# Self-attention scores as 32-row matmuls on the unmasked rotated queries, with the masked query copies removed

A Trainium2 kernel in raw Bass, reviewed for correctness before it was run.

## The reference

~~~python
import numpy as np
import jax
import jax.numpy as jnp
def _softmax(x, axis=-1):
    return jax.nn.softmax(x, axis=axis)
def _gelu(x):
    return jax.nn.gelu(x, approximate=True)
def _silu(x):
    return jax.nn.silu(x)
def _sigmoid(x):
    return jax.nn.sigmoid(x)
def _layernorm(x, axis=-1, eps=1e-05):
    m = jnp.mean(x, axis=axis, keepdims=True)
    v = jnp.var(x, axis=axis, keepdims=True)
    return (x - m) / jnp.sqrt(v + eps)
def _scatter_add(tgt, idx, src, axis=0):
    return tgt.at[idx].add(src)
def _segment_sum(src, seg, n):
    return jax.ops.segment_sum(src, seg, n)
kernel_name = 'mk_decoder_preln_d1_seqx_r8_847838'
def setup_inputs(seed: int=0):
    np.random.seed(seed)
    _w = jnp.asarray
    def _rec_inputs():
        import jax
        import jax.numpy as jnp
        _rk = jax.random.key(seed)
        x = -0.0003929 + 0.9999 * jax.random.normal(jax.random.fold_in(_rk, 1), (32, 56, 128), jnp.float32)
        _lenS = 56 - jax.random.randint(jax.random.fold_in(_rk, 7), (32,), 0, max(1, 56 // 4) + 1, jnp.int32)
        _lenS2 = 1500 - jax.random.randint(jax.random.fold_in(_rk, 8), (32,), 0, max(1, 1500 // 4) + 1, jnp.int32)
        _ctx_1024P = jax.random.normal(jax.random.fold_in(_rk, 11), (32, 16, 128), jnp.float32)
        _ctx_1024c = jax.random.dirichlet(jax.random.fold_in(_rk, 511), 0.3 * jnp.ones((16,), jnp.float32), (32, 1500))
        _ctx_1024t = jnp.einsum('bsk,bkd->bsd', _ctx_1024c, _ctx_1024P)
        _ctx_1024t = _ctx_1024t * jax.lax.rsqrt(jnp.mean(jnp.square(_ctx_1024t)) + 1e-12) * 0.953939
        ctx_1024 = 2.81802e-05 + 1.00001 * (_ctx_1024t + 0.3 * jax.random.normal(jax.random.fold_in(_rk, 611), (32, 1500, 128), jnp.float32))
        return (x, ctx_1024)
    x, ctx_1024 = _rec_inputs()
    def _L0_attn_setup():
        import jax, jax.numpy as jnp
        import numpy as np
        NHEAD = 16
        def _rope_cos_sin(T, D, dtype):
            inv_freq = 1.0 / 10000.0 ** (jnp.arange(0, D, 2, dtype=jnp.float32) / D)
            freqs = jnp.arange(T, dtype=jnp.float32)[:, None] * inv_freq[None, :]
            return (jnp.cos(freqs).astype(dtype), jnp.sin(freqs).astype(dtype))
        def _apply_rope(x, cos, sin):
            x1, x2 = (x[..., ::2], x[..., 1::2])
            return jnp.concatenate([x1 * cos - x2 * sin, x1 * sin + x2 * cos], axis=-1)
        key = jax.random.key(seed)
        k1, k2, k3, k4 = jax.random.split(key, 4)
        B, T, C = (2, 256, 128)
        s = 1.0 / np.sqrt(C)
        x = jax.random.normal(k1, (B, T, C), jnp.float32)
        w_qkv = jax.random.normal(k2, (3 * C, C), jnp.float32) * s
        w_proj = jax.random.normal(k3, (C, C), jnp.float32) * s
        b_proj = jax.random.normal(k4, (C,), jnp.float32) * 0.01
        return {'x': x, 'w_qkv': w_qkv, 'w_proj': w_proj, 'b_proj': b_proj}
    _L0_attn_all = _L0_attn_setup()
    _L0_attn_in = {k: v for k, v in _L0_attn_all.items() if k in ('w_qkv', 'w_proj', 'b_proj')}
    del _L0_attn_all
    def _L0_xattn_setup():
        import jax, jax.numpy as jnp
        import numpy as np
        DIM = 128
        V_DIM = 128
        NUM_HEADS = 8
        SCALE = (DIM // NUM_HEADS) ** (-0.5)
        key = jax.random.key(seed)
        ks = jax.random.split(key, 8)
        B, N, M = (4, 512, 512)
        s = 0.02
        return {'xq': jax.random.normal(ks[0], (B, N, DIM), jnp.float32), 'xk': jax.random.normal(ks[1], (B, M, DIM), jnp.float32), 'xv': jax.random.normal(ks[2], (B, M, V_DIM), jnp.float32), 'wq': jax.random.normal(ks[3], (DIM, DIM), jnp.float32) * s, 'wk': jax.random.normal(ks[4], (DIM, DIM), jnp.float32) * s, 'wv': jax.random.normal(ks[5], (V_DIM, V_DIM), jnp.float32) * s, 'w_proj': jax.random.normal(ks[6], (V_DIM, DIM), jnp.float32) * s, 'b_proj': jax.random.normal(ks[7], (DIM,), jnp.float32) * s}
    _L0_xattn_all = _L0_xattn_setup()
    _L0_xattn_in = {k: v for k, v in _L0_xattn_all.items() if k in ('wq', 'wk', 'wv', 'w_proj', 'b_proj')}
    del _L0_xattn_all
    def _L0_ffn_setup():
        import jax, jax.numpy as jnp
        import numpy as np
        B, S, H = (2, 128, 128)
        KD, NH, K = (128, 8, 8)
        NE = 8192
        NK = 32
        EPS = 1e-05
        key = jax.random.key(seed)
        ks = jax.random.split(key, 5)
        inputs = jax.random.normal(ks[0], (B, S, H), jnp.float32)
        bn_gamma = jnp.ones((H,), jnp.float32)
        bn_beta = jnp.zeros((H,), jnp.float32)
        w_q = jax.random.normal(ks[1], (2 * NH * KD, H), jnp.float32) * (1.0 / np.sqrt(H))
        keys_p = jax.random.normal(ks[2], (NH, NK, 2, KD), jnp.float32) * 0.02
        lim = float(np.sqrt(6.0 / (NE + H)))
        down = jax.random.uniform(ks[3], (NE, H), jnp.float32, -lim, lim)
        up = jax.random.uniform(ks[4], (NE, H), jnp.float32, -lim, lim)
        return {'inputs': inputs, 'bn_gamma': bn_gamma, 'bn_beta': bn_beta, 'w_q': w_q, 'keys_p': keys_p, 'down': down, 'up': up}
    _L0_ffn_all = _L0_ffn_setup()
    _L0_ffn_in = {k: v for k, v in _L0_ffn_all.items() if k in ('bn_gamma', 'bn_beta', 'w_q', 'keys_p', 'down', 'up')}
    del _L0_ffn_all
    return {'x': x, 'ctx_1024': ctx_1024, 'L0_attn_w_qkv': _L0_attn_in['w_qkv'], 'L0_attn_w_proj': _L0_attn_in['w_proj'], 'L0_attn_b_proj': _L0_attn_in['b_proj'], 'L0_xattn_wq': _L0_xattn_in['wq'], 'L0_xattn_wk': _L0_xattn_in['wk'], 'L0_xattn_wv': _L0_xattn_in['wv'], 'L0_xattn_w_proj': _L0_xattn_in['w_proj'], 'L0_xattn_b_proj': _L0_xattn_in['b_proj'], 'L0_ffn_bn_gamma': _L0_ffn_in['bn_gamma'], 'L0_ffn_bn_beta': _L0_ffn_in['bn_beta'], 'L0_ffn_w_q': _L0_ffn_in['w_q'], 'L0_ffn_keys_p': _L0_ffn_in['keys_p'], 'L0_ffn_down': _L0_ffn_in['down'], 'L0_ffn_up': _L0_ffn_in['up']}
def reference(x, ctx_1024, L0_attn_w_qkv, L0_attn_w_proj, L0_attn_b_proj, L0_xattn_wq, L0_xattn_wk, L0_xattn_wv, L0_xattn_w_proj, L0_xattn_b_proj, L0_ffn_bn_gamma, L0_ffn_bn_beta, L0_ffn_w_q, L0_ffn_keys_p, L0_ffn_down, L0_ffn_up):
    import jax
    import jax.numpy as jnp
    def _L0_attn_ref(x, w_qkv, w_proj, b_proj):
        import jax, jax.numpy as jnp
        import numpy as np
        NHEAD = 16
        def _rope_cos_sin(T, D, dtype):
            inv_freq = 1.0 / 10000.0 ** (jnp.arange(0, D, 2, dtype=jnp.float32) / D)
            freqs = jnp.arange(T, dtype=jnp.float32)[:, None] * inv_freq[None, :]
            return (jnp.cos(freqs).astype(dtype), jnp.sin(freqs).astype(dtype))
        def _apply_rope(x, cos, sin):
            x1, x2 = (x[..., ::2], x[..., 1::2])
            return jnp.concatenate([x1 * cos - x2 * sin, x1 * sin + x2 * cos], axis=-1)
        B, T, C = x.shape
        H = NHEAD
        D = C // H
        scale = D ** (-0.5)
        qkv = (x @ w_qkv.T).reshape(B, T, 3, H, D).transpose(2, 0, 3, 1, 4)
        q, k, v = (qkv[0], qkv[1], qkv[2])
        cos, sin = _rope_cos_sin(T, D, x.dtype)
        q = _apply_rope(q, cos, sin)
        k = _apply_rope(k, cos, sin)
        attn = jax.nn.softmax(jnp.einsum('bhqd,bhkd->bhqk', q, k) * scale, axis=-1)
        out = jnp.einsum('bhqk,bhkd->bhqd', attn, v).transpose(0, 2, 1, 3).reshape(B, T, C)
        return out @ w_proj.T + b_proj
    def _L0_xattn_ref(xq, xk, xv, wq, wk, wv, w_proj, b_proj):
        import jax, jax.numpy as jnp
        import numpy as np
        DIM = 128
        V_DIM = 128
        NUM_HEADS = 8
        SCALE = (DIM // NUM_HEADS) ** (-0.5)
        q = jnp.einsum('bnc,cd->bnd', xq, wq)
        k = jnp.einsum('bmc,cd->bmd', xk, wk)
        v = jnp.einsum('bmc,cd->bmd', xv, wv)
        attn = jnp.einsum('bnd,bmd->bnm', q, k) * SCALE
        attn = jax.nn.softmax(attn, axis=-1)
        x = jnp.einsum('bnm,bmd->bnd', attn, v)
        x = jnp.einsum('bnd,dc->bnc', x, w_proj) + b_proj
        return x
    def _L0_ffn_ref(inputs, bn_gamma, bn_beta, w_q, keys_p, down, up):
        import jax, jax.numpy as jnp
        import numpy as np
        B, S, H = (2, 128, 128)
        KD, NH, K = (128, 8, 8)
        NE = 8192
        NK = 32
        EPS = 1e-05
        b, s, d = inputs.shape
        x = inputs.reshape(b * s, d)
        mean = x.mean(axis=0)
        var = x.var(axis=0)
        xn = (x - mean) * jax.lax.rsqrt(var + EPS) * bn_gamma + bn_beta
        xn = xn.reshape(b, s, d)
        q = (xn @ w_q.T).reshape(b, s, 2, NH, KD).transpose(2, 0, 1, 3, 4)
        sim = jnp.einsum('pbnhd,hkpd->pbnhk', q, keys_p)
        scores, idx = jax.lax.top_k(sim, K)
        all_scores = (scores[0][..., :, None] + scores[1][..., None, :]).reshape(b, s, NH, K * K)
        all_idx = (idx[0][..., :, None] * NK + idx[1][..., None, :]).reshape(b, s, NH, K * K)
        sc, pk = jax.lax.top_k(all_scores, K)
        indices = jnp.take_along_axis(all_idx, pk, axis=-1)
        wd = down[indices]
        hmid = jnp.einsum('bnd,bnhkd->bnhk', inputs, wd)
        hmid = jax.nn.sigmoid(sc) * jax.nn.gelu(hmid, approximate=False)
        wu = up[indices]
        return jnp.einsum('bnhk,bnhkd->bnd', hmid, wu)
    x = x + _L0_attn_ref(_layernorm(x, axis=-1), L0_attn_w_qkv, L0_attn_w_proj, L0_attn_b_proj)
    x = x + _L0_xattn_ref(_layernorm(x, axis=-1), ctx_1024, ctx_1024, L0_xattn_wq, L0_xattn_wk, L0_xattn_wv, L0_xattn_w_proj, L0_xattn_b_proj)
    x = x + _L0_ffn_ref(_layernorm(x, axis=-1), L0_ffn_bn_gamma, L0_ffn_bn_beta, L0_ffn_w_q, L0_ffn_keys_p, L0_ffn_down, L0_ffn_up)
    return x
_drawn_inputs = setup_inputs
def setup_inputs(seed=0):
    import zlib
    import numpy as np
    out = dict(_drawn_inputs(seed))
    spreads = {'L0_ffn_bn_gamma': (1.0, 0.6), 'L0_ffn_bn_beta': (0.0, 0.8)}
    factors = {'L0_attn_b_proj': 5.708,
     'L0_xattn_wq': 8.0,
     'L0_xattn_wk': 8.0,
     'L0_xattn_b_proj': 2.759,
     'L0_ffn_w_q': 7.344,
     'L0_ffn_keys_p': 7.285,
     'L0_ffn_down': 7.154,
     'L0_ffn_up': 7.122}
    for name, (base, spread) in spreads.items():
        noise = np.random.default_rng([zlib.crc32(name.encode()), seed]).standard_normal(out[name].shape)
        drawn = base * np.exp(spread * noise) if base else spread * noise
        out[name] = jnp.asarray(drawn.astype(out[name].dtype))
    for name, factor in factors.items():
        out[name] = (out[name] * factor).astype(out[name].dtype)
    return out
~~~

## The kernel before

This version passed the check below.

Parts that the change does not touch are left out, as marked.

~~~python
import concourse.bass as bass
from concourse import mybir
from contextlib import ExitStack
F32 = mybir.dt.float32
F16 = mybir.dt.float16
U16 = mybir.dt.uint16
ALU = mybir.AluOpType
ACT = mybir.ActivationFunctionType
AX = mybir.AxisListType
B, T, C = 32, 56, 128
CTX = 1500
HEADS, HD = 16, 8
NH, NK, TOPK = 8, 32, 8
TP = 64
PAIRS = B // 2
AHEAD = 3
LOOPED = PAIRS - 2 * AHEAD
TOK = B * T
VW = 2 * HD + 2
ROWS = 125
NT = CTX // ROWS
BANK = 512
TG = 4
NG = NT // TG
SPREAD = 112
RING = 4
TILE = 128
DUOS = TOK // (2 * TILE)
EXPERTS = NK * NK
U, V = 128, 8
HK = NH * TOPK
NCAND = 20
SPANS = ((0, 1, 8, 0), (1, 1, 4, 8), (2, 2, 2, 12), (4, 4, 1, 16))
LN_EPS = 1e-5
BN_EPS = 1e-5
W_UP = 16384.0
PACK_A = [("wq", C), ("wqs", C), ("wk", C), ("wks", C), ("wv", C), ("wproj", C),
          ("xwq", C), ("xwk", C), ("xwv", C), ("xproj", C), ("ident", C), ("cos", 2 * TP), ("sin", 2 * TP),
          ("slot", 4), ("group", 4), ("bias1", C), ("bias2", C), ("gamma", 1), ("beta", 1)]
PACK_B = [("keys", 2 * NH * NK), ("down", EXPERTS), ("up", EXPERTS)]
def columns(pack):
    at, out = 0, {}
    for name, n in pack:
        out[name] = (at, at + n)
        at += n
    return out, at
class Chain:
    def __init__(self, eng, sem):
        self.eng, self.sem, self.base, self.n = eng, sem, 0, 0
    def did(self, ins):
        ins.then_inc(self.sem, 1)
        self.n += 1
        return ins
    def wait(self, but=0):
        self.eng.wait_ge(self.sem, self.base + self.n - but)
    def wait_apart(self, stand, but=0):
        self.wait(but)
        self.eng.sem_inc(stand, 1)
    def enter(self, i, per_pass):
        self.start, self.per_pass = self.n, per_pass
        self.base = i * per_pass
    def leave(self, passes):
        assert self.n - self.start == self.per_pass, (self.n - self.start, self.per_pass)
        self.n, self.base = self.start + self.per_pass * passes, 0
def decoder_block(nc, x, zeros, ctx, pack_a, pack_b, pack_q, out):
    ca, na = columns(PACK_A)
    cb, nb = columns(PACK_B)
    with ExitStack() as stack:
        def sb(name, shape, dt=F32):
            return stack.enter_context(nc.sbuf_tensor(name, shape, dt))
        def sem(name):
            return stack.enter_context(nc.semaphore(name))
        KA = sb("KA", [128, na])
        KB = sb("KB", [128, nb])
        def wa(name):
            return KA[:, ca[name][0]:ca[name][1]]
        def wb(name):
            return KB[:, cb[name][0]:cb[name][1]]
        ident = wa("ident")
        XA = sb("XA", [128, 4 * PAIRS * C])
        def xpart(n):
# ... lines 82 to 95 left out
        A2 = sb("A2", [128, C])
        Wvp = sb("Wvp", [128, C])
        Wsim = sb("Wsim", [128, 2 * NH * NK])
        CTXF = 2 * NT * C
        ARENA = RING * CTXF + 2 * CTXF + 2 * CTX + NT * 128 + 1536
        AR = sb("AR", [128, ARENA])
        used = [0]
        def take(n):
            at = used[0]
            used[0] += n
            assert used[0] <= ARENA, (used[0], ARENA)
            return AR[:, at:at + n]
        ring = [take(CTXF).rearrange("p (b t c) -> p b t c", b=2, t=NT) for _ in range(RING)]
        after_ring = used[0]
        ctxT = [take(2 * CTX).rearrange("p (b g m) -> p b g m", b=2, g=NG) for _ in range(2)]
        prob2 = [take(CTX) for _ in range(2)]
        prob2T = take(NT * 128).rearrange("p (t n) -> p t n", t=NT)
        q2 = [take(128) for _ in range(2)]
        o2 = take(128)
        oT = take(128)
        used[0] = after_ring
        xc = [take(C) for _ in range(2)]
        xcT = [take(128) for _ in range(2)]
        rope = take(4 * 128)
        rot_q = take(128)
        rot_k = take(128)
        qx = [take(4 * 128).rearrange("p (g n) -> p g n", g=4) for _ in range(2)]
        kx = [take(4 * 128).rearrange("p (g n) -> p g n", g=4) for _ in range(2)]
        prob1 = [take(HEADS * TP).rearrange("p (h k) -> p h k", h=HEADS) for _ in range(2)]
        prob1T = take(HEADS // 2 * 128).rearrange("p (h n) -> p h n", n=128)
        vx = [take(2 * HEADS // 2 * VW).rearrange("p (b h d) -> p b h d", b=2, d=VW) for _ in range(2)]
        att = take(C)
        attT = take(C)
        used[0] = 0
        gelu = take(V * TOK).rearrange("p (v n) -> p v n", v=V)
        pick_u = take(U * TILE // 2).bitcast(F16).rearrange("p (n u) -> p n u", u=U)
        neg1 = sb("neg1", [128, HEADS])
        inv1 = sb("inv1", [128, HEADS])
        max2 = sb("max2", [128, 1])
        nb2 = sb("nb2", [128, 1])
        sum2 = sb("sum2", [128, 2])
        inv2 = sb("inv2", [128, 2])
        bst = sb("bst", [128, 4, 6])
        bmv = sb("bmv", [128, 2])
        bsc = sb("bsc", [128, 4])
        spare = sb("spare", [128, 2])
        xbn = sb("xbn", [128, 2, TILE])
        x2s = sb("x2s", [128, 2, TILE])
        val = sb("val", [128, 2, 2, NH, TOPK])
        idx = sb("idx", [128, 2, 2, NH, TOPK], U16)
        idf = sb("idf", [128, 2, 2, NH, TOPK])
# ... lines 147 to 155 left out
        eu8 = sb("eu8", [128, TILE, V], U16)
        ev = sb("ev", [128, TILE], U16)
        w_hi = sb("w_hi", [128, TILE], F16)
        w_lo = sb("w_lo", [128, TILE], F16)
        pick_v = sb("pick_v", [128, V, TILE], F16)
        b_hi = sb("b_hi", [128, 2 * V, TILE], F16)
        b_lo = sb("b_lo", [128, 2 * V, TILE], F16)
        act_w = x2[:, :, :].rearrange("p a c -> p (a c)").rearrange("p (t v n) -> p t v n", t=2, v=V)
        iota_v = sb("iota_v", [128, V, TILE], U16)
        iota_u = sb("iota_u", [128, V], U16)
        iota_c = sb("iota_c", [128, NCAND, HK], U16)
        res = sb("res", [128, 2, C])
        PS = stack.enter_context(nc.psum_tensor("PS", [128, 8, BANK], F32))
        X_BANK = 5
        Q_BANKS = (0, 0, 0, 7)
        T_BANKS = ((3, 4), (5, 6), (3, 4))
        T_BANKS_0 = ((1, 2),) * 3
        P_BANKS = (5, 6, 3)
        TURNS = ((1, 0, 0), (1, 1, 1), (1, 2, 2), (0, 0, 4), (0, 1, 5), (0, 2, 6), (1, 3, 3), (0, 3, 0))
        def bank(n, a=0, b=BANK):
            return PS[:, n, a:b]
        s = {n: sem(n) for n in (
            "pads_in x_in0 x_in1 ka_in kb_in out_done ctx0 ctx1 ctx2 ctx3 "
            "dve pool apart apart_pool zeros_done folded fold_copied "
            "ln1_var ln1_std xc_ready xcT_psum xcT_ready qk_psum rope_ready rot_q_ready kx_ready qx_ready bias_added "
            "s1_psum s1_read v_psum vx_ready p1_ready p1T_psum p1T_ready o1_psum att_ready attT_psum attT_ready "
            "y1_psum x1_done "
            "ln_var ln_std ln_done t_psum t_copied q2_psum q2_copied q2_ready "
            "cT_psum0 cT_psum1 cT_a cT_d s2_psum m2_ready p2_ready p2T_psum p2T_a p2T_d o2_psum o2_ready o2T_psum oT_ready y2_psum x2_done "
            "bn_var bn_std bn_ready h_psum h_done iota_done "
            "xbn_ready sim_psum sim_read best_ready weight_ready index_ready hit_ready cand_ready expert_ready "
            "x2s_ready ew_psum ew_copied ew_read eu8_ready first_u picks mix_psum bank_spread mix_copied mixed out_psum res_ready").split()}
        block = stack.enter_context(nc.Block())
        @block.sync
        def _(sp):
            sp.sem_inc(s["out_done"], 16)
            rows_out = out.rearrange("b t c -> (b t) c")
            for b in range(2):
                sp.dma_start(x0[b * TP + T:(b + 1) * TP, :, :], zeros).then_inc(s["pads_in"], 16)
            rows_in = x.rearrange("(a b) t c -> b t a c", b=2)
            def load_rows(n):
                half = slice(n * PAIRS // 2, (n + 1) * PAIRS // 2)
                for b in range(2):
                    sp.dma_start(x0[b * TP:b * TP + T, half, :], rows_in[b, :, half, :]).then_inc(s[f"x_in{n}"], 16)
            load_rows(0)
            sp.dma_start(KA[:, :], pack_a).then_inc(s["ka_in"], 16)
            load_rows(1)
            sp.dma_start(KB[:, :], pack_b).then_inc(s["kb_in"], 16)
            def load(p, slot):
                src = ctx[bass.ds(2 * p, 2), :, :].rearrange("b (p t) c -> p b t c", t=NT)
                for a, z in ((0, SPREAD), (SPREAD, ROWS)):
                    sp.dma_start(ring[slot][a:z], src[a:z]).then_inc(s[f"ctx{slot}"], 16)
            for p in range(RING):
                load(p, p)
            sp.wait_ge(s["bias_added"], PAIRS)
            sp.dma_start(fwq, pack_q).then_inc(s["kb_in"], 16)
            with sp.Fori(0, PAIRS // RING - 1) as i:
# ... lines 213 to 216 left out
                sp.wait_ge(s["res_ready"], i + 2)
                sp.dma_start(rows_out[bass.ds(i * 2 * TILE, 2 * TILE), :].rearrange("(t p) c -> p t c", p=TILE),
                             res[:, :, :]).then_inc(s["out_done"], 16)
            sp.wait_ge(s["out_done"], 16 * DUOS + 16)
        @block.gpsimd
        def _(pool):
            ch = Chain(pool, s["pool"])
            for n in range(2):
                ch.did(nc.gpsimd.memset(prob1[n][:, :, T:TP], 0.0))
                ch.did(nc.gpsimd.memset(vx[n], 0.0))
            ch.wait()
            for n in range(2):
                ch.did(nc.gpsimd.memset(vx[n][0:TP, :, :, 2 * HD:2 * HD + 1], 1.0))
            ch.wait()
            for n in range(2):
                ch.did(nc.gpsimd.memset(vx[n][TP:128, :, :, 2 * HD + 1:VW], 1.0))
            ch.wait()
            pool.sem_inc(s["zeros_done"], 1)
            pool.wait_ge(s["ka_in"], 16)
            for name in ("pads_in", "x_in0", "x_in1"):
                pool.wait_ge(s[name], 32)
            def rotate(p, par):
                pool.wait_ge(s["rope_ready"], p + 1)
                pool.sem_inc(s["apart_pool"], 1)
                nc.gpsimd.tensor_tensor(rot_q, rope[:, 0:128], rope[:, 256:384], ALU.add).then_inc(s["rot_q_ready"], 1)
                pool.wait_ge(s["rot_q_ready"], p + 1)
                pool.sem_inc(s["apart_pool"], 1)
                nc.gpsimd.tensor_tensor(qx[par], rot_q.rearrange("p (o n) -> p o n", o=1).to_broadcast([128, 4, 128]),
                                        wa("group").rearrange("p (g o) -> p g o", o=1).to_broadcast([128, 4, 128]), ALU.mult).then_inc(s["qx_ready"], 1)
                nc.gpsimd.tensor_tensor(x1[:, bass.ds(p, 1), :], x0[:, bass.ds(p, 1), :],
                                        wa("bias1").rearrange("p (o c) -> p o c", o=1), ALU.add).then_inc(s["bias_added"], 1)
                pool.wait_ge(s["qx_ready"], p + 1)
                pool.sem_inc(s["apart_pool"], 1)
            rotate(0, 0)
            rotate(1, 1)
            with pool.Fori(1, PAIRS // 2) as i:
                for j in range(2):
                    rotate(2 * i + j, j)
            ch.did(nc.gpsimd.memset(b_hi[:, :, :], 0.0))
            ch.did(nc.gpsimd.memset(b_lo[:, :, :], 0.0))
            ch.did(nc.gpsimd.iota(iota_v[:, :, :], pattern=[[1, V], [0, TILE]], base=0, channel_multiplier=0))
            ch.did(nc.gpsimd.iota(iota_u[:, :], pattern=[[1, V]], base=0, channel_multiplier=0))
            ch.did(nc.gpsimd.iota(iota_c[:, :, :], pattern=[[1, NCAND], [0, HK]], base=0, channel_multiplier=0))
            ch.did(nc.gpsimd.tensor_copy(ident16[:, :], ident))
            ch.wait()
            pool.sem_inc(s["iota_done"], 1)
            pool.wait_ge(s["q2_copied"], 1)
            for p in range(2):
                nc.gpsimd.tensor_copy(q2[p], q2T[:, p * 128:(p + 1) * 128]).then_inc(s["q2_ready"], 1)
            pool.wait_ge(s["q2_copied"], 4)
            with pool.Fori(0, PAIRS // 2 - 1) as i:
                for j in range(2):
                    pool.wait_ge(s["s2_psum"], 2 * i + (j + 1))
                    pool.sem_inc(s["apart_pool"], 1)
                    nc.gpsimd.tensor_copy(q2[j], q2T[:, bass.ds((2 * i + 2 + j) * 128, 128)]).then_inc(s["q2_ready"], 1)
            def numbers(i, t):
                pool.wait_ge(s["index_ready"], 2 * i + (t + 1))
                pool.sem_inc(s["apart_pool"], 1)
                ch.did(nc.gpsimd.tensor_scalar(idf[:, t, 0], idx[:, t, 0], float(NK), 0.0, ALU.mult, ALU.add))
                ch.did(nc.gpsimd.tensor_copy(idf[:, t, 1], idx[:, t, 1]))
                ch.wait()
                for a0, na_, nb_, at in SPANS:
                    ch.did(nc.gpsimd.tensor_tensor(
                        cexp[:, at:at + na_ * nb_, t, :].rearrange("p (a b) h -> p a b h", b=nb_),
                        idf[:, t, 0, :, a0:a0 + na_].rearrange("p h (a o) -> p a o h", o=1).to_broadcast([128, na_, nb_, NH]),
                        idf[:, t, 1, :, 0:nb_].rearrange("p h (o b) -> p o b h", o=1).to_broadcast([128, na_, nb_, NH]), ALU.add))
            def experts(i, t):
                if t == 0:
                    pool.wait_ge(s["cand_ready"], 2 * i + 2)
                ch.wait()
                pool.wait_ge(s["hit_ready"], 2 * i + (t + 1))
                h4 = hit[:, :, t, :].rearrange("p c (h k) -> p c h k", h=NH)
                nc.gpsimd.tensor_tensor(h4, h4, cexp[:, :, t, :].rearrange("p c (h o) -> p c h o", o=1).to_broadcast([128, NCAND, NH, TOPK]),
                                        ALU.mult).then_inc(s["expert_ready"], 1)
            def mix(i, gated):
                pool.wait_ge(s["mix_copied"], i + 1)
                pool.wait_ge(s["h_done"], (V // 2) * (i + 1))
                if gated:
                    pool.wait_ge(s["cand_ready"], 2 * i + 5)
                pool.sem_inc(s["apart_pool"], 1)
                for t in range(2):
                    nc.gpsimd.tensor_tensor(act_w[:, t], act_w[:, t], gelu[:, :, bass.ds(i * 2 * TILE + t * TILE, TILE)], ALU.mult).then_inc(s["mixed"], 1)
            def round_ahead(i):
                for t in range(2):
# ... lines 301 to 304 left out
            def duo(i, ahead=True):
                mix(i - 1, ahead)
                if ahead:
                    round_ahead(i + 1)
            with pool.Fori(0, (DUOS - 3) // 2) as i:
                ch.enter(i, 24)
                for j in range(2):
# ... lines 312 to 321 left out
        def at(p, n):
            return isinstance(p, int) and p == n
        def self_attention(eng, step, chain=None, per_pass=0):
            for p in range(-AHEAD, AHEAD):
                step(p, p % 2)
# ... lines 327 to 336 left out
        def _(act):
# ... lines 338 to 343 left out
            def first_deviations(n):
                half = slice(n * PAIRS // 2, (n + 1) * PAIRS // 2)
                act.wait_ge(s["ln1_var"], n + 1)
                nc.scalar.activation(rstd[:, half], veps[:, half], ACT.Sqrt).then_inc(s["ln1_std"], 1)
            first_deviations(0)
            act.sem_inc(s["res_ready"], 1)
# ... lines 350 to 364 left out
            def row_copy(p, par):
                act.wait_ge(s["xcT_psum"], p + 1)
                nc.scalar.activation(xcT[par], bank(6, 256, 384), ACT.Copy).then_inc(s["xcT_ready"], 1)
            def prob_copy(p):
                for g in range(2):
# ... lines 370 to 448 left out
            def token_copies(n0, n1):
                for n in range(n0, n1):
                    normal, g, b = TURNS[n]
                    act.wait_ge(s["t_psum"], 4 + n + 1)
                    nc.scalar.activation((xlT if normal else x2T)[:, g * 448:(g + 1) * 448].rearrange("p (a t) -> p a t", t=T),
                                         bank(b).rearrange("p (a t) -> p a t", t=TP)[:, :, 0:T], ACT.Copy).then_inc(s["t_copied"], 1)
            token_copies(0, 2)
            out_copy(15)
# ... lines 457 to 531 left out
        def _(dve):
# ... lines 533 to 565 left out
            def first_inverse(n):
                dve.wait_ge(s["ln1_std"], n + 1)
                inverse(n * PAIRS // 2, (n + 1) * PAIRS // 2)
            first_norm(0)
            first_inverse(0)
            dve.wait_ge(s["ka_in"], 16)
            def normed(p, par):
                nc.vector.tensor_scalar(xc[par], x0[:, bass.ds(p, 1), :].rearrange("p o c -> p (o c)"), mv[:, bass.ds(p, 1), 0],
                                        rstd[:, bass.ds(p, 1)], ALU.subtract, ALU.mult).then_inc(s["xc_ready"], 1)
            def rotate(p, par):
                dve.wait_ge(s["qk_psum"], p + 1)
                if after(p, 1):
                    dve.wait_ge(s["rot_q_ready"], p)
                nc.vector.tensor_tensor(rope.rearrange("p (t r n) -> p t r n", t=2, r=2), bank(0).rearrange("p (t r n) -> p t r n", t=2, r=2),
                                        KA[:, ca["cos"][0]:ca["sin"][1]].rearrange("p (t o n) -> p t o n", t=2, o=1).to_broadcast([128, 2, 2, 128]),
                                        ALU.mult).then_inc(s["rope_ready"], 1)
                dve.wait_ge(s["rope_ready"], p + 1)
                if after(p, 1):
                    dve.wait_ge(s["kx_ready"], p)
                ch.did(nc.vector.tensor_tensor(rot_k, rope[:, 128:256], rope[:, 384:512], ALU.add))
                ch.wait()
                nc.vector.tensor_tensor(kx[par], rot_k.rearrange("p (o n) -> p o n", o=1).to_broadcast([128, 4, 128]),
                                        wa("slot").rearrange("p (g o) -> p g o", o=1).to_broadcast([128, 4, 128]), ALU.mult).then_inc(s["kx_ready"], 1)
            def softmax(p, par):
                dve.wait_ge(s["s1_psum"], p + 1)
                S = PS[:, 1:3, :].rearrange("p b (h k) -> p (b h) k", k=TP)[:, :, 0:T]
                ch.did(nc.vector.tensor_reduce(neg1[:, :], S, AX.X, ALU.max, negate=True))
                ch.wait()
                nc.vector.tensor_tensor(prob1[par][:, :, 0:T], S, neg1[:, :].rearrange("p (h o) -> p h o", o=1).to_broadcast([128, HEADS, T]),
                                        ALU.add).then_inc(s["s1_read"], 1)
            def normalise1(p):
                dve.wait_ge(s["o1_psum"], p + 1)
# ... lines 598 to 600 left out
                nc.vector.tensor_tensor(att.rearrange("p (h a d) -> p h a d", a=2, d=HD), o[:, :, 0:2 * HD].rearrange("p h (a d) -> p h a d", a=2),
                                        inv1[:, :].rearrange("p (h a o) -> p h a o", a=2, o=1).to_broadcast([128, HEADS // 2, 2, HD]),
                                        ALU.mult).then_inc(s["att_ready"], 1)
            def residual1(p):
                dve.wait_ge(s["y1_psum"], p + 1)
                dve.wait_ge(s["bias_added"], p + 1)
                nc.vector.tensor_tensor(x1[:, bass.ds(p, 1), :], bank(7, 128, 256).rearrange("p (o n) -> p o n", o=1),
                                        x1[:, bass.ds(p, 1), :], ALU.add).then_inc(s["x1_done"], 1)
                dve.wait_ge(s["x1_done"], p + 1)
                pair_stats(x1, p)
# ... lines 611 to 652 left out
            def residual(p, par):
                dve.wait_ge(s["y2_psum"], p + 1)
                nc.vector.tensor_tensor(x2[:, bass.ds(p, 1), :], bank(7, 256, 384).rearrange("p (o n) -> p o n", o=1),
                                        x1[:, bass.ds(p, 1), :], ALU.add).then_inc(s["x2_done"], 1)
                dve.wait_ge(s["x2_done"], p + 2)
                pair_stats(x2, p)
            def normalise(p, par):
                dve.wait_ge(s["o2_psum"], p + 1)
                nc.vector.tensor_scalar(o2, bank(7, 0, 128), inv2[:, par:par + 1], None, ALU.mult).then_inc(s["o2_ready"], 1)
            ctx_copies(0, 0, (2,), T_BANKS_0)
            dve.wait_ge(s["ln_std"], 2)
# ... lines 664 to 719 left out
            ch.wait()
            nc.vector.tensor_tensor(bsc[:, 3:4], wa("beta"), bsc[:, 0:1], ALU.subtract).then_inc(s["bn_ready"], 1)
            dve.sem_inc(s["sim_read"], 2)
            def best_keys(i, t):
# ... lines 724 to 773 left out
            def picks(i):
# ... lines 775 to 783 left out
                for t in range(2):
                    for dst, w in ((b_hi, w_hi), (b_lo, w_lo)):
                        r = slice(t * HK, (t + 1) * HK)
                        ch.did(nc.vector.tensor_tensor(dst[r, t * V:(t + 1) * V, :], pick_v[r, :, :],
                                                       w[r, :].rearrange("p (o n) -> p o n", o=1).to_broadcast([HK, V, TILE]), ALU.mult))
                for a in range(1, U // V):
                    ch.did(nc.vector.tensor_single_scalar(pick_u[:, :, a * V:(a + 1) * V], eu8[:, :, :], a * V, op=ALU.is_equal))
                ch.wait()
                dve.sem_inc(s["picks"], 1)
            dve.wait_ge(s["iota_done"], 1)
            for t in range(2):
# ... lines 795 to 811 left out
            for b in range(4):
                dve.wait_ge(s["bank_spread"], b + 1)
                for t in range(2):
                    n0 = (DUOS - 1) * 2 * TILE + t * TILE + b * 32
                    last = nc.vector.scalar_tensor_tensor(
                        act_w[:, t, :, b * 32:(b + 1) * 32], bank(b).rearrange("p (n t v) -> p t v n", t=2, v=V)[:, t], 1.0 / W_UP,
                        gelu[:, :, n0:n0 + 32], ALU.mult, ALU.mult)
                    last.then_inc(s["mixed" if b == 3 else "dve"], 1)
                    ch.n += b < 3
# ... lines 821 to 823 left out
        def _(pe):
            mm = nc.tensor.matmul
            one = dict(start=True, stop=True)
            pe.wait_ge(s["ka_in"], 16)
            def projections(p, par):
                pe.wait_ge(s["xcT_ready"], p + 1)
                if after(p, 1):
                    pe.wait_ge(s["rope_ready"], p)
                for n, w in enumerate(("wq", "wk", "wqs", "wks")):
                    last = mm(bank(0, n * 128, n * 128 + 128), wa(w), xcT[par], **one)
                last.then_inc(s["qk_psum"], 1)
            def turn1(p):
                pe.wait_ge(s["att_ready"], p + 1)
                if after(p, 1):
                    pe.wait_ge(s["x1_done"], p)
                nc.tensor.transpose(bank(7, 0, 128), att, ident).then_inc(s["attT_psum"], 1)
            def values(p, par):
                if after(p, 1):
                    pe.wait_ge(s["vx_ready"], 2 * p)
                for b in range(2):
                    for a in range(2):
                        last = mm(bank(5, b * 64, b * 64 + 64)[a * TP:(a + 1) * TP, :], xcT[par][:, b * TP:(b + 1) * TP],
                                  wa("wv")[:, a * 64:a * 64 + 64], **one)
                last.then_inc(s["v_psum"], 1)
            def turn_rows(p, par):
                pe.wait_ge(s["xc_ready"], p + 1)
                if after(p, 5):
                    pe.wait_ge(s["att_ready"], p - 3)
                nc.tensor.transpose(bank(6, 256, 384), xc[par], ident).then_inc(s["xcT_psum"], 1)
            def scores1(p, par, half):
                if half == 0:
                    pe.wait_ge(s["qx_ready"], p + 1)
                    pe.wait_ge(s["kx_ready"], p + 1)
                    if after(p, 1):
                        pe.wait_ge(s["s1_read"], p)
                for g in (2 * half, 2 * half + 1):
                    for b in range(2):
                        o = PS[b * TP:(b + 1) * TP, 1 + g // 2, (g % 2) * 256:(g % 2) * 256 + 256].rearrange("p (h k) -> p h k", k=TP)[:, :, 0:T]
                        last = mm(o, qx[par][:, g, b * TP:(b + 1) * TP], kx[par][:, :, b * TP:b * TP + T], **one)
                if half:
                    last.then_inc(s["s1_psum"], 1)
            def project1(p):
                pe.wait_ge(s["attT_ready"], p + 1)
                mm(bank(7, 128, 256), attT, wa("wproj"), **one).then_inc(s["y1_psum"], 1)
            def prob_transposes(p, par):
                pe.wait_ge(s["p1_ready"], p + 1)
                for h in range(HEADS // 2):
                    last = nc.tensor.transpose(bank(3 + h // 4, (h % 4) * 128, (h % 4) * 128 + 128),
                                               prob1[par][:, 2 * h:2 * h + 2, :].rearrange("p h k -> p (h k)"), ident)
                    if h % 4 == 3:
                        last.then_inc(s["p1T_psum"], 1)
            def products1(p, par):
                pe.wait_ge(s["xcT_ready"], min(p + 4, PAIRS) if isinstance(p, int) else p + 4)
                pe.wait_ge(s["vx_ready"], 2 * p + 2)
                for h in range(HEADS // 2):
                    if h % 4 == 0:
                        pe.wait_ge(s["p1T_ready"], 2 * p + (1 + h // 4))
                    for b in range(2):
                        last = mm(bank(6, h * VW, (h + 1) * VW)[b * TP:(b + 1) * TP, :],
                                  prob1T[:, h, b * TP:(b + 1) * TP], vx[par][:, b, h, :], **one)
                last.then_inc(s["o1_psum"], 1)
            def arrived(slot, use):
                pe.wait_ge(s[f"ctx{slot}"], 32 * use)
            def fold_projections():
                pe.wait_ge(s["rope_ready"], PAIRS)
                mm(bank(0, 0, 128), wa("xwq"), wa("xwk"), **one).then_inc(s["folded"], 1)
                mm(bank(0, 128, 256), wa("xwv"), wa("xproj"), **one).then_inc(s["folded"], 1)
            def fold_keys(n0, n1):
                pe.wait_ge(s["kb_in"], 32)
                for n in range(n0, n1):
                    last = mm(bank(7, n * NK, (n + 1) * NK), fwq[:, n * C:(n + 1) * C], wb("keys")[:, n * NK:(n + 1) * NK], **one)
                if n1 == 2 * NH:
                    last.then_inc(s["folded"], 1)
            def ctx_transposes(p, slot, groups=range(NG), banks=T_BANKS):
                for g in groups:
                    for b in range(2):
# ... lines 900 to 904 left out
                        for k in range(TG):
                            last = nc.tensor.transpose(bank(banks[g][b], k * ROWS, (k + 1) * ROWS), ring[slot][0:ROWS, b, g * TG + k, :],
                                                       ident[0:ROWS, 0:ROWS])
                        last.then_inc(s[f"cT_psum{b}"], 1)
# ... lines 909 to 917 left out
            def queries(g):
# ... lines 919 to 923 left out
                else:
                    pe.wait_ge(s["x1_done"], PAIRS)
                mm(bank(Q_BANKS[g]), A2[:, :], xl2T[:, g * BANK:(g + 1) * BANK], **one).then_inc(s["q2_psum"], 1)
            def step(p, par):
                if at(p, PAIRS - 1):
# ... lines 929 to 959 left out
            def scores(p, par):
# ... lines 961 to 966 left out
                last.then_inc(s["s2_psum"], 1)
            def products(p, par, slot):
                pe.wait_ge(s["p2_ready"], p + 1)
                for g in range(NG):
# ... lines 971 to 988 left out
            def project(p):
                pe.wait_ge(s["oT_ready"], p + 1)
                mm(bank(7, 256, 384), oT, Wvp[:, :], **one).then_inc(s["y2_psum"], 1)
            queries(1)
            ctx_transposes(0, 0, (2,), T_BANKS_0)
# ... lines 994 to 1007 left out
            products(0, 0, 0)
            def step(p, par, slot, use):
                arrived((slot + 1) % RING, use)
                ctx_transposes(p + 1, (slot + 1) % RING, (0,))
# ... lines 1012 to 1064 left out
            def key_scores(i, t):
                pe.wait_ge(s["xbn_ready"], 2 * i + (t + 1))
                pe.wait_ge(s["sim_read"], 2 * i + (t + 1))
                mm(bank(4 + t), xbn[:, t, :], Wsim[:, :], **one).then_inc(s["sim_psum"], 1)
            def weight_transpose(i):
                pe.wait_ge(s["weight_ready"], 2 * i + 2)
# ... lines 1071 to 1073 left out
            def expert_transposes(i):
                pe.wait_ge(s["expert_ready"], 2 * i + 2)
                for n in range(NCAND):
                    last = mm(bank(6, 0, 128), hit[:, n, :, :].rearrange("p t k -> p (t k)"), ident16[:, :], start=n == 0, stop=n == NCAND - 1)
                last.then_inc(s["ew_psum"], 1)
            def spread(i, by_bank=False):
# ... lines 1080 to 1083 left out
                for n in range(TILE):
                    o = bank(n // 32, (n % 32) * 16, (n % 32) * 16 + 16)
                    mm(o, pick_u[:, n, :], b_hi[:, :, n], start=True, stop=False)
                    last = mm(o, pick_u[:, n, :], b_lo[:, :, n], start=False, stop=True)
                    if by_bank and n % 32 == 31:
                        last.then_inc(s["bank_spread"], 1)
                if not by_bank:
                    last.then_inc(s["mix_psum"], 1)
            def gather(i):
# ... lines 1093 to 1095 left out
                for t in range(2):
                    o = bank(7, t * 128, t * 128 + 128)
                    mm(o, x2s[:, t, :], ident, start=True, stop=False)
                    pe.wait_ge(s["mixed"], 2 * i + (t + 1))
                    for v in range(V):
                        last = mm(o, act_w[:, t, v, :], wb("up")[:, v * C:(v + 1) * C], start=False, stop=v == V - 1)
                last.then_inc(s["out_psum"], 1)
            def duo(i):
# ... lines 1104 to 1113 left out
            key_scores(0, 0)
            key_scores(0, 1)
            key_scores(1, 0)
            duo(0)
            with pe.Fori(0, (DUOS - 3) // 2) as i:
                for j in range(2):
                    duo(2 * i + (1 + j))
            duo(DUOS - 2)
            duo(DUOS - 1)
            gather(DUOS - 1)
def constants():
    import numpy as np
    p = np.arange(128)
    inv = (1.0 / 10000.0 ** (np.arange(0, HD, 2, dtype=np.float32) / np.float32(HD))).astype(np.float32)
    ang = np.arange(T, dtype=np.float32)[None, :] * inv[(p % HD) // 2][:, None]
    cos = np.zeros((128, 2, TP), np.float32)
    sin = np.zeros((128, 2, TP), np.float32)
    cos[:, :, :T] = np.cos(ang)[:, None, :]
    sin[:, :, :T] = np.where(p % 2 == 0, -1.0, 1.0)[:, None, None] * np.sin(ang)[:, None, :]
    four = np.arange(4)
    return {
        "ident": np.eye(128, dtype=np.float32),
        "cos": cos.reshape(128, 2 * TP).astype(np.float32), "sin": sin.reshape(128, 2 * TP).astype(np.float32),
        "slot": ((p // HD % 4)[:, None] == four).astype(np.float32),
        "group": ((p // 32)[:, None] == four).astype(np.float32),
    }
def kernel(**inputs):
    import numpy as np
    import concourse.bacc as bacc
    from concourse.bass_utils import run_bass_kernel_spmd
    a = {k: np.asarray(v) for k, v in inputs.items()}
    qkv = a["L0_attn_w_qkv"]
    swapped = qkv.reshape(3 * C // 2, 2, C)[:, ::-1].reshape(3 * C, C)
    row = lambda b: np.broadcast_to(b[None, :], (128, C))
    cols = {
        "wq": qkv[:C].T, "wqs": swapped[:C].T, "wk": qkv[C:2 * C].T, "wks": swapped[C:2 * C].T,
        "wv": qkv[2 * C:].reshape(HEADS // 2, 2, HD, C).transpose(1, 0, 2, 3).reshape(C, C).T,
        "wproj": a["L0_attn_w_proj"].T,
        "xwq": a["L0_xattn_wq"].T, "xwk": a["L0_xattn_wk"].T, "xwv": a["L0_xattn_wv"].T, "xproj": a["L0_xattn_w_proj"],
        "bias1": row(a["L0_attn_b_proj"]), "bias2": row(a["L0_xattn_b_proj"]),
        "gamma": a["L0_ffn_bn_gamma"][:, None], "beta": a["L0_ffn_bn_beta"][:, None],
        "keys": a["L0_ffn_keys_p"].transpose(3, 2, 0, 1).reshape(C, -1),
        "down": a["L0_ffn_down"][:EXPERTS].reshape(U, V, C).transpose(2, 1, 0).reshape(C, -1),
        "up": a["L0_ffn_up"][:EXPERTS].reshape(U, V * C),
        **constants(),
    }
    arrays = {
        "x": np.ascontiguousarray(a["x"]), "zeros": np.zeros((TP - T, PAIRS, C), np.float32), "ctx": np.ascontiguousarray(a["ctx_1024"]),
        "pack_a": np.ascontiguousarray(np.concatenate([cols[n] for n, _ in PACK_A], axis=1)),
        "pack_b": np.ascontiguousarray(np.concatenate([cols[n] for n, _ in PACK_B], axis=1)),
        "pack_q": np.ascontiguousarray(a["L0_ffn_w_q"].reshape(2 * NH, C, C).transpose(1, 0, 2).reshape(C, -1)),
    }
    nc = bacc.Bacc("TRN2", target_bir_lowering=False, num_devices=1)
    args = [nc.dram_tensor(n, v.shape, mybir.dt.from_np(v.dtype), kind="ExternalInput").ap() for n, v in arrays.items()]
    out = nc.dram_tensor("out", (B, T, C), F32, kind="ExternalOutput").ap()
# ... lines 1169 to 1172 left out
~~~

## The change

The four head groups of a pair no longer need query copies masked to one group over a 128-row contraction. Each score matmul now contracts only the 32 channels of its group, reading `rot_q` and `kx` at partitions `32 * g`. Pool therefore drops one large multiply and two self-waits per pair, and `qx`, `qx_ready` and the `group` constant go away. `rot_q` becomes a pair of buffers, and the score order alternates between PSUM banks 1 and 2 so that neighbouring row tiles do not share a bank.

~~~diff
--- before.py
+++ after.py
@@ -35,9 +35,9 @@
 BN_EPS = 1e-5
 W_UP = 16384.0
 PACK_A = [("wq", C), ("wqs", C), ("wk", C), ("wks", C), ("wv", C), ("wproj", C),
           ("xwq", C), ("xwk", C), ("xwv", C), ("xproj", C), ("ident", C), ("cos", 2 * TP), ("sin", 2 * TP),
-          ("slot", 4), ("group", 4), ("bias1", C), ("bias2", C), ("gamma", 1), ("beta", 1)]
+          ("slot", 4), ("bias1", C), ("bias2", C), ("gamma", 1), ("beta", 1)]
 PACK_B = [("keys", 2 * NH * NK), ("down", EXPERTS), ("up", EXPERTS)]
 def columns(pack):
     at, out = 0, {}
     for name, n in pack:
@@ -116,11 +116,10 @@
         used[0] = after_ring
         xc = [take(C) for _ in range(2)]
         xcT = [take(128) for _ in range(2)]
         rope = take(4 * 128)
-        rot_q = take(128)
+        rot_q = [take(128) for _ in range(2)]
         rot_k = take(128)
-        qx = [take(4 * 128).rearrange("p (g n) -> p g n", g=4) for _ in range(2)]
         kx = [take(4 * 128).rearrange("p (g n) -> p g n", g=4) for _ in range(2)]
         prob1 = [take(HEADS * TP).rearrange("p (h k) -> p h k", h=HEADS) for _ in range(2)]
         prob1T = take(HEADS // 2 * 128).rearrange("p (h n) -> p h n", n=128)
         vx = [take(2 * HEADS // 2 * VW).rearrange("p (b h d) -> p b h d", b=2, d=VW) for _ in range(2)]
@@ -176,9 +175,9 @@
             return PS[:, n, a:b]
         s = {n: sem(n) for n in (
             "pads_in x_in0 x_in1 ka_in kb_in out_done ctx0 ctx1 ctx2 ctx3 "
             "dve pool apart apart_pool zeros_done folded fold_copied "
-            "ln1_var ln1_std xc_ready xcT_psum xcT_ready qk_psum rope_ready rot_q_ready kx_ready qx_ready bias_added "
+            "ln1_var ln1_std xc_ready xcT_psum xcT_ready qk_psum rope_ready rot_q_ready kx_ready bias_added "
             "s1_psum s1_read v_psum vx_ready p1_ready p1T_psum p1T_ready o1_psum att_ready attT_psum attT_ready "
             "y1_psum x1_done "
             "ln_var ln_std ln_done t_psum t_copied q2_psum q2_copied q2_ready "
             "cT_psum0 cT_psum1 cT_a cT_d s2_psum m2_ready p2_ready p2T_psum p2T_a p2T_d o2_psum o2_ready o2T_psum oT_ready y2_psum x2_done "
@@ -237,17 +236,11 @@
                 pool.wait_ge(s[name], 32)
             def rotate(p, par):
                 pool.wait_ge(s["rope_ready"], p + 1)
                 pool.sem_inc(s["apart_pool"], 1)
-                nc.gpsimd.tensor_tensor(rot_q, rope[:, 0:128], rope[:, 256:384], ALU.add).then_inc(s["rot_q_ready"], 1)
-                pool.wait_ge(s["rot_q_ready"], p + 1)
-                pool.sem_inc(s["apart_pool"], 1)
-                nc.gpsimd.tensor_tensor(qx[par], rot_q.rearrange("p (o n) -> p o n", o=1).to_broadcast([128, 4, 128]),
-                                        wa("group").rearrange("p (g o) -> p g o", o=1).to_broadcast([128, 4, 128]), ALU.mult).then_inc(s["qx_ready"], 1)
+                nc.gpsimd.tensor_tensor(rot_q[par], rope[:, 0:128], rope[:, 256:384], ALU.add).then_inc(s["rot_q_ready"], 1)
                 nc.gpsimd.tensor_tensor(x1[:, bass.ds(p, 1), :], x0[:, bass.ds(p, 1), :],
                                         wa("bias1").rearrange("p (o c) -> p o c", o=1), ALU.add).then_inc(s["bias_added"], 1)
-                pool.wait_ge(s["qx_ready"], p + 1)
-                pool.sem_inc(s["apart_pool"], 1)
             rotate(0, 0)
             rotate(1, 1)
             with pool.Fori(1, PAIRS // 2) as i:
                 for j in range(2):
@@ -851,16 +844,17 @@
                     pe.wait_ge(s["att_ready"], p - 3)
                 nc.tensor.transpose(bank(6, 256, 384), xc[par], ident).then_inc(s["xcT_psum"], 1)
             def scores1(p, par, half):
                 if half == 0:
-                    pe.wait_ge(s["qx_ready"], p + 1)
+                    pe.wait_ge(s["rot_q_ready"], p + 1)
                     pe.wait_ge(s["kx_ready"], p + 1)
                     if after(p, 1):
                         pe.wait_ge(s["s1_read"], p)
-                for g in (2 * half, 2 * half + 1):
-                    for b in range(2):
+                for b in range(2):
+                    for g in (half, half + 2):
+                        r = slice(32 * g, 32 * g + 32)
                         o = PS[b * TP:(b + 1) * TP, 1 + g // 2, (g % 2) * 256:(g % 2) * 256 + 256].rearrange("p (h k) -> p h k", k=TP)[:, :, 0:T]
-                        last = mm(o, qx[par][:, g, b * TP:(b + 1) * TP], kx[par][:, :, b * TP:b * TP + T], **one)
+                        last = mm(o, rot_q[par][r, b * TP:(b + 1) * TP], kx[par][r, :, b * TP:b * TP + T], **one)
                 if half:
                     last.then_inc(s["s1_psum"], 1)
             def project1(p):
                 pe.wait_ge(s["attT_ready"], p + 1)
@@ -1134,9 +1128,8 @@
     return {
         "ident": np.eye(128, dtype=np.float32),
         "cos": cos.reshape(128, 2 * TP).astype(np.float32), "sin": sin.reshape(128, 2 * TP).astype(np.float32),
         "slot": ((p // HD % 4)[:, None] == four).astype(np.float32),
-        "group": ((p // 32)[:, None] == four).astype(np.float32),
     }
 def kernel(**inputs):
     import numpy as np
     import concourse.bacc as bacc
~~~

## The check

The check is the build for the chip, then a run in the instruction-level simulator with its race detector on. The run must end, and the outputs must be finite and agree with the reference within bounds. The ways it can end:

A. it passes
B. a data race: two accesses to the same memory (SBUF, PSUM or DRAM) that nothing orders, a PSUM bank conflict among them
C. a semaphore race: a wait that different increments can meet, or an increment or clear that is not ordered with a wait and can change what the wait sees
D. deadlock or hang: instructions wait on each other for ever, whether the build finds the cycle, the simulator stops, or the run times out
E. NaN or inf turns up in an output or on the way
F. wrong values: finite, but they differ from the reference by more than the check allows
G. a read of memory that was never written or still holds another tile's data, or an access out of bounds
H. the build refuses the kernel: no space, an operand or instruction that the hardware rules do not allow, or a check of the builder such as low-precision accumulation
I. the chip stops the program with an error

## The review, before the run

**Values.** Channel p belongs to head p//8, so rows 32g..32g+31 hold heads 4g..4g+3. `kx` still masks by `slot`, so column block s of group g is head 4g+s. It lands at bank 1+g//2, column (g%2)*256+64s, which is block 4g+s of the `S` view that `softmax` reads. The rows left out were multiplied by zero before. Over both halves, g takes 0, 2, 1, 3 for each b, so all eight blocks are written once.

**rot_q, read after write.** Pool writes `rot_q[par]` and increments `rot_q_ready` once per pair. PE waits `pe.wait_ge(s["rot_q_ready"], p + 1)` before half 0. All 128 columns and partitions are written, so no read is uninitialised.

**rot_q, overwrite.** Pair p+2 reuses the slot of pair p. Pool first waits `rope_ready` ≥ p+3. DVE writes that rope only after `qk_psum` ≥ p+3, which PE raises in `projections(p+2)`. The old `qx[par]` had two buffers and this same chain, with the same PE reader. The removed self-waits ordered only Pool's own accesses to the single `rot_q`: its read after its write, and the next overwrite after that read.

**rope.** DVE still waits `rot_q_ready` ≥ p before overwriting rope. Pool's increment comes from the instruction that reads it.

**Semaphores.** `rot_q_ready` reaches 16, with Pool as its only incrementer and DVE and PE as waiters. `bias_added` also stays at one per pair, in Pool order. `rotate` does not use `Chain`, so the `enter(i, 24)` accounting is untouched. No shown line still names `qx_ready`, `qx` or `group`. No wait cycle appears, since PE now waits on an earlier event than before.

**PSUM.** Half 0 now writes banks 1 and 2, where it used to write bank 1 only. The wait on `s1_read` ≥ p sits in half 0 and covers both banks, and `s1_psum` still follows the last matmul of half 1. Every matmul is a complete start/stop group, so a later start clears only bits. The Trainium skill's PSUM page says different row tiles must not write one bank and quadrant together. Within a half, row tiles 0 and 64 (or 32 and 96) go to different banks. Groups 0 and 1 share bank 1 across the halves, and what is issued between the halves is not shown.

**Arena offsets.** Relative to `after_ring`, the following buffers moved:
- `kx` is at 1408..2432.
- `prob1[0]` is at 2432..3456 and `prob1[1]` at 3456..4480.
- `prob1T` is at 4480..5504 and `vx` at 5504..6080.
- `att` and `attT` are at 6080..6336.

`ctxT[0]` is 0..3000, so `prob1[0]` now overlaps its second batch: 68 columns of group 1 and all of group 2. Early context transposes use banks 1 and 2, so they must follow the last scores. `prob_transposes(14)` should already be issued by then, and the copies wait for a later PE completion. `kx` is read only by PE scores. `prob1T` and `vx` meet `ctxT[1]`, filled after the last `products1`. The order looks sound, but the PE tail step is not shown.

**Constants.** `cos` and `sin` stay adjacent, so `KA[:, ca["cos"][0]:ca["sin"][1]]` holds. The host pack follows `PACK_A`, so it shrinks by the same four columns.

**Build rules.** Both operands start at the same partition, 0, 32, 64 or 96, with K=32 and M=64; outputs start at 0 or 64. The Trainium skill's TensorE page allows row positions 0/32/64/96 taken from the operands' start. fp32 column tiles at 64 are already used by `values`. Row offsets, 96 in particular, are new here, and no explicit tile position is passed.

The least trust belongs to the operand slices with `r = slice(32 * g, 32 * g + 32)` at g=3, where the builder must infer row tile 96. The moved overlay of `prob1[0]` on `ctxT[0]` comes second.

A 0.68, B 0.09, C 0.02, D 0.02, E 0.01, F 0.03, G 0.02, H 0.12, I 0.01

Forecast: A

## The result

The version failed with a data race.

~~~text
PsumBankConflict: PSUM bank conflict (core 0): PE WRITE(PS) and the earlier PE WRITE(PS) both use PSUM bank 1, partitions 0-31, and nothing orders them: the earlier instruction is PE instruction #15 and engine PE is only synchronized with PE instructions through #6. PSUM collision: two Tensor Engine matmuls from different row tiles (stationary operands at SBUF partitions 0 and 32, tiling mode 32x64) write the same PSUM bank quadrant (partitions 0-63 and 0-63) without ordering. The PE array runs different row tiles of one tiling mode concurrently; on trn2 this is NRT error 1004 (PSUM_COLLISION) at 4 or more fp32 columns per matmul and silently wrong sums at 1-2 columns. Order the two with a semaphore wait, or put them on different banks. (neuron-cc's scheduler fences such pairs, in a pass concourse does not run; Tile serializes the accesses to each PSUM bank.)
Prior Instruction I-2585 :  PE Matmult wait:S[kx_ready]>=1 out=[dt.float32@PS_set+512:[[4096, 64], [64, 4], [1, 56]]] in=[dt.float32@AR_set+13696:[[24504, 32], [128, 4], [1, 56]], dt.float32@AR_set+13312:[[24504, 32], [1, 64]]] start_tensor_calc=True stop_tensor_calc=True tile_size=(32, 64) tile_position=(0, 0) 
Current Instruction I-2591 :  PE Matmult out=[dt.float32@PS_set+768:[[4096, 64], [64, 4], [1, 56]]] in=[dt.float32@AR_set+797824:[[24504, 32], [128, 4], [1, 56]], dt.float32@AR_set+797440:[[24504, 32], [1, 64]]] start_tensor_calc=True stop_tensor_calc=True tile_size=(32, 64) tile_position=(32, 0) 
~~~

## The repair

A later version passed the same check. Against the failing version:

~~~diff
--- before.py
+++ after.py
@@ -170,19 +170,19 @@
         T_BANKS = ((3, 4), (5, 6), (3, 4))
         T_BANKS_0 = ((1, 2),) * 3
         P_BANKS = (5, 6, 3)
         TURNS = ((1, 0, 0), (1, 1, 1), (1, 2, 2), (0, 0, 4), (0, 1, 5), (0, 2, 6), (1, 3, 3), (0, 3, 0))
         def bank(n, a=0, b=BANK):
             return PS[:, n, a:b]
         s = {n: sem(n) for n in (
             "pads_in x_in0 x_in1 ka_in kb_in out_done ctx0 ctx1 ctx2 ctx3 "
             "dve pool apart apart_pool zeros_done folded fold_copied "
-            "ln1_var ln1_std xc_ready xcT_psum xcT_ready qk_psum rope_ready rot_q_ready kx_ready bias_added "
+            "ln1_var ln1_std xc_ready xcT_psum xcT_ready qk_psum rope_ready rot_q_ready s1_half kx_ready bias_added "
             "s1_psum s1_read v_psum vx_ready p1_ready p1T_psum p1T_ready o1_psum att_ready attT_psum attT_ready "
             "y1_psum x1_done "
             "ln_var ln_std ln_done t_psum t_copied q2_psum q2_copied q2_ready "
             "cT_psum0 cT_psum1 cT_a cT_d s2_psum m2_ready p2_ready p2T_psum p2T_a p2T_d o2_psum o2_ready o2T_psum oT_ready y2_psum x2_done "
             "bn_var bn_std bn_ready h_psum h_done iota_done "
             "xbn_ready sim_psum sim_read best_ready weight_ready index_ready hit_ready cand_ready expert_ready "
             "x2s_ready ew_psum ew_copied ew_read eu8_ready first_u picks mix_psum bank_spread mix_copied mixed out_psum res_ready").split()}
         block = stack.enter_context(nc.Block())
         @block.sync
@@ -843,23 +843,27 @@
                 if after(p, 5):
                     pe.wait_ge(s["att_ready"], p - 3)
                 nc.tensor.transpose(bank(6, 256, 384), xc[par], ident).then_inc(s["xcT_psum"], 1)
             def scores1(p, par, half):
                 if half == 0:
                     pe.wait_ge(s["rot_q_ready"], p + 1)
                     pe.wait_ge(s["kx_ready"], p + 1)
                     if after(p, 1):
                         pe.wait_ge(s["s1_read"], p)
+                else:
+                    pe.wait_ge(s["s1_half"], p + 1)
                 for b in range(2):
                     for g in (half, half + 2):
                         r = slice(32 * g, 32 * g + 32)
                         o = PS[b * TP:(b + 1) * TP, 1 + g // 2, (g % 2) * 256:(g % 2) * 256 + 256].rearrange("p (h k) -> p h k", k=TP)[:, :, 0:T]
                         last = mm(o, rot_q[par][r, b * TP:(b + 1) * TP], kx[par][r, :, b * TP:b * TP + T], **one)
+                if half == 0:
+                    last.then_inc(s["s1_half"], 1)
                 if half:
                     last.then_inc(s["s1_psum"], 1)
             def project1(p):
                 pe.wait_ge(s["attT_ready"], p + 1)
                 mm(bank(7, 128, 256), attT, wa("wproj"), **one).then_inc(s["y1_psum"], 1)
             def prob_transposes(p, par):
                 pe.wait_ge(s["p1_ready"], p + 1)
                 for h in range(HEADS // 2):
                     last = nc.tensor.transpose(bank(3 + h // 4, (h % 4) * 128, (h % 4) * 128 + 128),
~~~

## Which parts matter

Each of these was run through the same check:

- only the part of the repair at lines 179 to 179 (from `"ln1_var ln1_std xc_ready xcT_psum xcT_ready qk_psum rope_ready rot_q_`) of the failing version: failed with a data race, as before
- the repair without its part at lines 852 to 852 (from `for b in range(2):`) of the failing version: failed with a data race, as before
- the repair without its part at lines 857 to 857 (from `if half:`) of the failing version: deadlocked ("DeadlockException: Deadlock detected! / simulate(): machine quiescent with 60 timeline(s) still parked — deadlock: /   core 0 I-1244: parked on SemWait { wait: SyncWait { sync_type: semaphore, id: 128, ant_name: Some("s1_psum"), wait_mode: sem_ge_imm, wait_value: Some(1), wait_reg: None }, receive_overhead_ns: 7 }")

## Why

**The fault.** `scores1` now contracts 32 rows per matmul, with both operands taken at `r = slice(32 * g, 32 * g + 32)`. Each group g therefore runs on its own PE row tile, at row 32g. The destination bank is still `1 + g // 2`, so groups 0 and 1 share bank 1 and groups 2 and 3 share bank 2.

The loop `for g in (half, half + 2)` keeps the two row tiles of one half in different banks. Half 0 uses row 0 in bank 1 and row 64 in bank 2. Half 1 uses row 32 in bank 1 and row 96 in bank 2. Across the halves each bank is written from two row tiles, and nothing in `scores1` orders the halves. Half 0 raises no semaphore, because the only increment stands under `if half:`. Half 1 waits for nothing, because all three waits stand under `if half == 0:`.

**The message, counted out.**
- I-2585 writes PS+512, which is bank 1, column 0, on 64 partitions. Its tile position is (0, 0), so it is g=0, b=0. Its wait `kx_ready>=1` is `p + 1`, so p=0.
- I-2591 writes PS+768, which is bank 1, column 256, so g=1. Its stationary address is 797440 = 13312 + 32 × 24504, the same buffer 32 partitions down, at tile position (32, 0).
- Both use buffer 0, so p is even in both. A later even pair would stand behind `pe.wait_ge(s["s1_read"], p)`, which follows pair 0's `s1_psum`. The unordered partner is therefore half 1 of pair 0.

The checker states that PE is known to have completed only through its instruction #6, while I-2585 is #15. Program order on PE does not count as ordering between different row tiles of one tiling mode that write one bank and quadrant.

**Why the earlier version passed.** It also put groups 0 and 1 into bank 1 with no wait between them. Each matmul then contracted all 128 partitions, so there was only one row tile. The narrowing of the operands made the old bank layout a conflict unless the writes are ordered.

**The repair.** The last matmul of half 0 increments `s1_half`, and half 1 waits for `s1_half` ≥ p + 1. There is one increment per pair, so the count matches. The Trainium skill's TensorE page says matmuls complete in program order, so the last one's completion covers g=0 and g=2 for both b. Half 1 starts only afterwards. This is a cure, since it adds the missing order and does not merely silence the check. The reverse case, half 1 of one pair against half 0 of the next, was already ordered through `s1_psum`, `softmax` and `s1_read`.

**The parts.**
- The semaphore name alone leaves the race, as it only declares.
- Without the wait (line 852) the race is as before, so the increment alone orders nothing.
- Without the increment (line 857) the run deadlocks. In code order, PE reaches the wait on `s1_half` first in half 1, and the matmul that raises `s1_psum` comes after it. PE waits for an increment that no longer exists. The printed timeline, parked on `s1_psum` ≥ 1, waits for PE in turn. That fits `softmax(0)`, though the message names no engine.

Wait and increment are therefore both needed. Leaving out the name alone was not run.

**No part in it.** The repair leaves alone the doubled `rot_q`, the removal of `qx`, `qx_ready` and `group`, and the moved arena offsets. The repaired version passes with all of them.

**Not settled.** The instructions between the halves are left out, and how far the two writes would overlap in time is not shown. Placing the halves in separate banks, as the message offers, was not run.

## On a chip

The harm is real in kind: the Trainium skill's PSUM page records, from measurement on trn2, that two TensorE writes from different row tiles of one tiling mode into one bank and quadrant raise error 1004 at four or more fp32 columns, and these matmuls write 4 × 56 = 224. Whether this pair would overlap in time on a chip is not shown, since three matmuls of half 0, and perhaps others, stand between the two.

## The review in hindsight

The review stated the governing rule and named the very pair: "Groups 0 and 1 share bank 1 across the halves, and what is issued between the halves is not shown." There it stopped. It gave B 0.09 and forecast A, so the suspicion was left open but priced as if closed.

The assumption was that unseen instructions between the halves might order them. The order that the checker's message asks for within one bank is a semaphore wait, and the shown body of `scores1` has neither end of one. Half 0's matmuls carry no `then_inc`, and half 1 begins with no `wait_ge`. The left-out lines could have helped through some other PE instruction's increment that came back as a PE wait inside that gap, but that possibility was no ground for 0.68 on A.

The line "The wait on `s1_read` ≥ p sits in half 0 and covers both banks" is true. It guards against the previous pair's reader and says nothing about the two halves of one pair.

The least trust went to the row offset of 96 and to the moved overlay of `prob1[0]`. The repaired version keeps both and passes. The checks of values, the reuse of `rot_q` and the semaphore counts also stand.

## What to carry to other kernels

When a matmul's contraction is cut from 128 rows to 32-row slices, its row tile follows the operands' start partition, and a bank layout that was safe with one row tile must be checked again. List the row tile, bank and quadrant of every matmul across the whole group and not only within one inner loop. Two different row tiles of one tiling mode in one bank and quadrant need an explicit drain between them, or a semaphore raised on completion of the earlier matmul, or of a matmul issued after it, and awaited before the later one; program order on PE is not accepted. Add increment and wait together: here the increment alone left the race, and the wait alone deadlocked.
